# A change to a kernel

A Trainium2 kernel in raw Bass. Each change is traced through the code before it is run; then its result is given, and at the end why.

## The inputs

From the reference program:

~~~python
kernel_name = 'mk_xattn_ffn_d1_seqx_r4_b9a22c'
~~~

The reference program's inputs, by name, type and shape:

~~~text
x: float32 [4, 512, 512]
ctx_1024: float32 [4, 512, 256]
L0_xattn_Wq: float32 [512, 512]
L0_xattn_bq: float32 [512]
L0_xattn_Wk: float32 [256, 512]
L0_xattn_bk: float32 [512]
L0_xattn_Wv: float32 [256, 512]
L0_xattn_bv: float32 [512]
L0_xattn_Wkv_dca: float32 [256, 1024]
L0_xattn_bkv_dca: float32 [1024]
L0_xattn_qn_w: float32 [32]
L0_xattn_qn_b: float32 [32]
L0_xattn_kn_w: float32 [32]
L0_xattn_kn_b: float32 [32]
L0_xattn_kn_dca_w: float32 [32]
L0_xattn_kn_dca_b: float32 [32]
L0_xattn_Wo: float32 [512, 512]
L0_xattn_bo: float32 [512]
L0_ffn_lut: float32 [16]
L0_ffn_gate_idx: int32 [1376, 512]
L0_ffn_up_idx: int32 [1376, 512]
L0_ffn_down_idx: int32 [512, 1376]
~~~

## The kernel

This version passes the check below. Parts that the changes do not touch are left out, as marked.

~~~python
from contextlib import ExitStack
import concourse.bass as bass
from concourse import mybir
F32 = mybir.dt.float32
F16 = mybir.dt.float16
I32 = mybir.dt.int32
ALU = mybir.AluOpType
ACT = mybir.ActivationFunctionType
AX_X = mybir.AxisListType.X
AX_XY = mybir.AxisListType.XY
P = 128
B, S, D = 4, 512, 512
KD = 256
H, HD = 16, 32
DCA = 16
INTER = 1376
NLUT = 16
T = S // P
KQ, KC = D // P, KD // P
G = H * HD // P
HG = P // HD
NU = 2 * T
NQ = T * G
NS = 2 * NQ
NR = 2 * G * T
IT = -(-INTER // P)
LAST = INTER - (IT - 1) * P
WCOLS = 2 * KQ * INTER + IT * D
NCH = 3 * IT
NJ, NR4 = 4, 4
STAGES, EARLY = 4, 2
QK_SCALE = float(HD) ** -0.5
WS = 256.0
EPS_X, EPS_H = 1e-5, 1e-6
SQ = HD + 1
PARAMS = ("qw", "qb", "kw", "kb", "kw0", "kb0")
assert NJ * NR4 == NLUT and T == 4 and HG * HD == P
def block_at(it):
    return WCOLS if it == IT else it * (2 * KQ * P + D)
def gate_up_at(which, i, it):
    return block_at(it) + (which * KQ + i) * (P if it < IT - 1 else LAST)
def down_at(it):
    return block_at(it + 1) - D
CHUNKS = [span for it_ in range(IT) for span in (
    (block_at(it_), gate_up_at(1, 0, it_)), (gate_up_at(1, 0, it_), down_at(it_)), (down_at(it_), block_at(it_ + 1)))]
S_ONE = NU + 1
S_SHIFT = S_ONE + NS
S_TWO = S_SHIFT + 2
DOWN_PARTS = ((0, 2), (2, 4), (4, 6), (6, 8), (8, IT))
PIECES = ([(kind, it, half) for it in range(IT) for kind in ("gate", "up") for half in (0, 1)]
          + [("down", t, part) for t in range(T) for part in range(len(DOWN_PARTS))])
PER_SLOT = {2: 1, 3: 2, 4: 1, 5: 2, 6: 1, 7: 1, 8: 2}
PER_SLOT.update({S_ONE + m: 1 for m in range(NS)})
PER_SLOT.update({S_SHIFT: 4, S_SHIFT + 1: 2})
PER_SLOT.update({S_TWO + n_: 1 for n_ in range(G * T)})
FFN_FROM = {slot: sum(c for o, c in PER_SLOT.items() if o < slot) for slot in PER_SLOT}
assert sum(PER_SLOT.values()) == len(PIECES)
def pieces_in(slot):
    return PIECES[FFN_FROM[slot]:FFN_FROM[slot] + PER_SLOT[slot]] if slot in PER_SLOT else []
def slot_of(piece):
    return next(slot for slot in sorted(PER_SLOT) if piece in pieces_in(slot))
def later(slot, lag):
    return min(slot - (slot - S_ONE) % 2 + lag, S_SHIFT) if S_ONE <= slot < S_SHIFT else slot
TANH_AT = {it: later(slot_of(("gate", it, 1)), 1) for it in range(IT)}
USE_AT = {it: later(slot_of(("gate", it, 1)), 3) for it in range(IT)}
H_AT = {it: later(slot_of(("up", it, 1)), 3) for it in range(IT)}
H_AT[IT - 1] = S_SHIFT + 1
EVAC_AT = {t: slot_of(("down", t, len(DOWN_PARTS) - 1)) for t in range(T)}
LOOKUPS = {S_ONE + 2 * i + 1: 1 for i in range(NQ)}
LOOKUPS.update({S_SHIFT + 1: 1})
LOOKUPS.update({S_TWO + n_: 1 for n_ in range(G * T)})
LOOKUP_FROM = {slot: sum(c for o, c in LOOKUPS.items() if o < slot) for slot in LOOKUPS}
assert sum(LOOKUPS.values()) == NCH
def lookups_in(slot):
    return range(LOOKUP_FROM[slot], LOOKUP_FROM[slot] + LOOKUPS[slot]) if slot in LOOKUPS else ()
NORM_AT = {0: 0, 3: 1, 6: 2, 9: 3}
TURN_AT = {2: 0, 5: 1, 8: 2, 11: 3}
KEY_TILES = (1, 2, 3, 0)
def tile_of_unit(u):
    return u if u < T else KEY_TILES[u - T]
def nth(batch, per, k):
    base, ahead = batch
    return base * per + (ahead * per + k)
def xattn_ffn(nc, A, out):
    nc.disable_value_cache = True
    ctx = ExitStack()
    with ctx:
        def sb(name, shape, dt):
            return ctx.enter_context(nc.sbuf_tensor(name, shape, dt))
        wf_hi = sb("wf_hi", [P, WCOLS], F16)
        wf_lo = sb("wf_lo", [P, WCOLS], F16)
# ... lines 92 to 119 left out
        def cut(n):
            a = at[0]
            at[0] += n
            assert at[0] <= words, at[0]
            return arena[:, a:a + n]
        def tiles16(n):
            return [cut(n * S // 2).bitcast(F16).rearrange("p (k s) -> p k s", k=n) for _ in range(2)]
# ... lines 127 to 132 left out
        v_sb = cut(T * D).rearrange("p (t n) -> p t n", t=T)
        ctx_raw = arena[:, a_v:a_v + KC * S]
        a_p = at[0]
        probs = [cut(HG * S).rearrange("p (j s) -> p j s", j=HG) for _ in range(2)]
# ... lines 137 to 167 left out
        at[0] = a_xT2
        st_d = cut(KC * 2 * D).rearrange("p (k n) -> p k n", k=KC)
        assert at[0] <= a_aug
        at[0] = a_xT2
        st_o = cut(G * D)
        x_first = [xs[0], xs[1], x2[:, 0, :], x2[:, 1, :]]
        at[0] = a_x
        wide = lambda: cut(NR4 * 256).bitcast(F16)
        oh_late = [wide() for _ in range(2)]
        l_rep = [wide() for _ in range(2)]
        l_oh = [wide() for _ in range(2)] + oh_late
        ctx_first = cut(KC * S)
        assert at[0] <= a_s
        at[0] = a_s
        sum_q = cut(KQ * H).rearrange("p (k h) -> p k h", k=KQ)
        sum_b, sum_k = cut(H), cut(KC * H)
        sum_d = cut(KC * H).rearrange("p (k h) -> p k h", k=KC)
        sel_b = cut(4)
        bvm, bvd = cut(G), cut(G)
        st_b = cut(D)
        st_ln = cut(len(PARAMS) * HD).rearrange("p (n d) -> p n d", d=HD)
        sel_ln = cut(len(PARAMS) * HD).rearrange("p (n d) -> p n d", d=HD)
        STEP = block_at(1)
        c_at = WCOLS - D
        i_at = c_at - STAGES * 2 * STEP
        l_idx = [wf_lo[:, i_at + i * 2 * STEP:i_at + (i + 1) * 2 * STEP].bitcast(I32) for i in range(STAGES)]
        l_c = [wf_lo[:, c_at + i * P:c_at + (i + 1) * P].rearrange("p (q k) -> p q k", q=NJ) for i in range(2)]
        l_small = wf_lo[:, c_at + 2 * P:WCOLS].bitcast(F32)
        eye4, eye4b = l_small[:, 0:32], l_small[:, 32:64]
        lut_w, lut_l, l_j = (l_small[:, 64 + 4 * i:68 + 4 * i] for i in range(3))
        lut_h = l_small[:, 76:78].bitcast(F16)
        assert i_at >= 0
        ps = ctx.enter_context(nc.psum_tensor("ps", [P, 8, 512], F32))
        SC, VB, TB, AB, FB = 0, 0, 2, 4, 6
        XB = AB + 1
        LB2 = (TB, TB + 1, FB, FB + 1)
        LB0 = (VB, VB + 1, TB, TB + 1)
        ps16 = lambda bank: ps[:, bank, :].bitcast(F16)
        pair_bank = lambda m: SC + 2 * (m % 3)
        proj_bank = lambda u, first: AB + (u % 4 if first else (u + 1) % 2)
        names = """wq_in0 wq_in1 wq_in2 wq_in3 wk_in wv_in wd_in wo_in bias_in ln_in bv_in lut_in idx_in0 idx_in1 idx_in2 idx_in3
            idx_16 rep_in0 rep_in1
            ident_set eye_set caug_zero ind_set selb_set sel_set pat_set pool_chain dve_chain lut_ready j_set pick_set par_set bvs_set
            wq_sum wq_cent wq_hi wq_lo wk_sum wk_cent wk_hi wk_lo wv_hi wv_lo wd_sum wd_cent wd_hi wd_lo wo_hi wo_lo
            b_sum b_cent b_hi b_lo
            sq_eps oh_set oh_used l_out
            x_in0 x_in1 x_in2 x_in3 ctx_in res_in0 res_in1 res_in2 res_in3 out_stored0 out_stored1 out_stored2 out_stored3
            cT_hi cT_lo c0_zero c0_set
            stat1 mean1 var1 rstd1 xn1 ps1 hi1 lo1 st1 xt1 stat2 mean2 var2 rstd2 xn2 ps2 hi2 lo2 st2 xt2
            proj_done v_done v_evac sq_set hsum_set hrstd_set qn_set tr_ps tr_hi tr_lo
            S_done max_set S_exp dca_max sd_set ed_set den_set ln_set shift_set c_hi c_set aug_ps aug_set
            ST_done probs_set pv_done aT_hi aT_lo wo_done x2_set
            gate_done up_done tanh_set gate_used h_set h_hi h_lo down_done down_evac""".split() + [f"idx_out{it}" for it in range(IT)]
        s = {n: ctx.enter_context(nc.semaphore(n)) for n in names}
        heads = lambda a: a.rearrange("p (h d) -> p h d", d=HD)
        rows = lambda it: P if it < IT - 1 else LAST
        row = lambda name, lo, hi: A[name][lo:hi].rearrange("(o n) -> o n", o=1)
        idx16 = nc.dram_tensor("idx16", (P, WCOLS), F16, kind="Internal").ap()
        block = ctx.enter_context(nc.Block())
        @block.sync
        def _(sp):
            def load_x(t, src, dst):
                sp.dma_start(dst, src).then_inc(s[f"x_in{t}"], 16)
            flat = A["x"].rearrange("b s n -> (b s n)")
            flat_out = out.rearrange("b s n -> (b s n)")
            tile_of = lambda a, first: a[bass.ds(first, P * D)].rearrange("(p n) -> p n", n=D)
            xaddr = lambda base, ahead, t: base * (S * D) + (ahead * (S * D) + t * (P * D))
            def load_idx(it):
                if it >= STAGES:
                    sp.wait_ge(s["idx_16"], it - STAGES + 1)
                m = rows(it)
                gate_up = A["idx"][:, 0:2 * KQ * INTER].rearrange("p (i n) -> p i n", i=2 * KQ)[:, :, it * P:it * P + m]
                down = A["idx"][:, 2 * KQ * INTER + it * D:2 * KQ * INTER + (it + 1) * D]
                dst = l_idx[it % STAGES]
                sp.dma_start(dst[:, 0:2 * KQ * m].rearrange("p (i n) -> p i n", i=2 * KQ), gate_up).then_inc(s[f"idx_in{it % STAGES}"], 16)
                sp.dma_start(dst[:, 2 * KQ * m:2 * KQ * m + D], down).then_inc(s[f"idx_in{it % STAGES}"], 16)
            def store_idx(it):
                cols = slice(block_at(it), block_at(it + 1))
                sp.wait_ge(s["idx_16"], it + 1)
                sp.dma_start(idx16[:, cols], wf_hi[:, cols]).then_inc(s[f"idx_out{it}"], 16)
                if it + STAGES < IT:
                    load_idx(it + STAGES)
            def load_rep(c):
                lo, hi = CHUNKS[c]
                if c % 3 == 0:
                    sp.wait_ge(s[f"idx_out{c // 3}"], 16)
                if c >= 2:
                    sp.wait_ge(s["oh_set"], NJ * (c - 1))
                src = idx16[:, lo:hi].rearrange("(g k) n -> k g n", g=NR4)
                for r in range(NR4):
                    dst = l_rep[c % 2][r * 32:(r + 1) * 32, 0:NR4 * (hi - lo)].rearrange("p (g n) -> p g n", g=NR4)
                    sp.dma_start(dst, src).then_inc(s[f"rep_in{c % 2}"], 16)
# ... lines 260 to 268 left out
            sp.dma_start(st_kv[1].rearrange("p (k n) -> p k n", k=KC), by_chunk("Wv")).then_inc(s["wv_in"], 16)
            sp.dma_start(ctx_first.rearrange("p (k n) -> p k n", k=KC),
                         A["ctxT"][0].rearrange("(k p) n -> p k n", p=P)).then_inc(s["ctx_in"], 16)
            sp.dma_start(st_d, by_chunk("Wkv_dca")).then_inc(s["wd_in"], 16)
# ... lines 273 to 284 left out
            def staged(kind, t, bt):
                sp.wait_ge(s[f"hi{kind}"], (nth(bt, T, t + 1)))
                sp.wait_ge(s[f"st{kind}"], (nth((bt[0], bt[1] - 1) if kind == 1 else bt, T, t + 1)))
            def turn(kind, t):
                st, dst = (x_st, xT) if kind == 1 else (x2_st, xT2)
                for i in range(2):
                    sp.dma_start_transpose(dst[i][:, :, t * P:(t + 1) * P], st[i][t]).then_inc(s[f"xt{kind}"], 16)
# ... lines 292 to 304 left out
            def residual_row(b):
                return A["x"][bass.ds(b, 1)].rearrange("a (t p) n -> p (a t) n", p=P)
            def load_residual(t, src):
                sp.dma_start(x2[:, t, :], src[:, t, :]).then_inc(s[f"res_in{t}"], 16)
            sp.wait_ge(s["oh_used"], NJ * NCH)
            first = residual_row(0)
            for t in range(T):
                load_residual(t, first)
            def load_context(b, done):
                sp.wait_ge(s["pv_done"], done)
                sp.dma_start(ctx_raw.rearrange("p (k n) -> p k n", k=KC),
                             A["ctxT"][bass.ds(b, 1)].rearrange("a (k p) n -> p (a k) n", p=P)).then_inc(s["ctx_in"], 16)
            load_context(1, G * T)
            def store(f, t):
                dst = tile_of(flat_out, (xaddr(f, 0, t)))
                sp.wait_ge(s["down_evac"], (f * T + (t + 1)))
                sp.dma_start(dst, x2[:, t, :]).then_inc(s[f"out_stored{t}"], 16)
            def replace(f, t, src):
                store(f, t)
                sp.wait_ge(s[f"out_stored{t}"], f * 16 + 16)
                load_residual(t, src)
# ... lines 326 to 355 left out
        def _(pool):
            n = [0]
            turns = [0]
            def take_wait():
                turns[0] = turns[0] % 4 + 1
                pool.tensor_tensor(idle[:, turns[0]:turns[0] + 1], mhalf[:, 0:1], mhalf[:, 0:1], ALU.mult)
            def link(ins):
                n[0] += 1
                ins.then_inc(s["pool_chain"], 1)
                pool.wait_ge(s["pool_chain"], n[0])
# ... lines 366 to 394 left out
            def convert(it):
                lo, hi = block_at(it), block_at(it + 1)
                pool.wait_ge(s[f"idx_in{it % STAGES}"], 32 * (it // STAGES + 1))
                pool.tensor_copy(wf_hi[:, lo:hi], l_idx[it % STAGES][:, 0:hi - lo]).then_inc(s["idx_16"], 1)
            def lookup_constants():
                pool.wait_ge(s["lut_in"], 16 * NR4)
                link(pool.tensor_scalar(lut_w, lut_w, WS, 0.0, ALU.mult, ALU.add))
                link(pool.tensor_scalar(lut_h, lut_w, 1.0, 0.0, ALU.mult, ALU.add))
                link(pool.tensor_tensor(lut_l, lut_w, lut_h, ALU.subtract))
                eyes = eye4.unsqueeze(1).to_broadcast([P, NJ, 32])
                pool.tensor_tensor(l_c[0], eyes, lut_h.unsqueeze(2).to_broadcast([P, NJ, 32]), ALU.mult)
                pool.tensor_tensor(l_c[1], eyes, lut_l.unsqueeze(2).to_broadcast([P, NJ, 32]), ALU.mult).then_inc(s["lut_ready"], 1)
            def shift_patterns():
                pool.wait_ge(s["ind_set"], 1)
                pool.tensor_copy(patT[:, 1, :, :], ind[:, :, 0:1].to_broadcast([P, G, P]))
                pool.tensor_copy(patT[:, 0, :, 0:DCA], ind[:, :, 1:2].to_broadcast([P, G, DCA]))
                pool.tensor_copy(patT[:, 0, :, DCA:P], ind[:, :, 0:1].to_broadcast([P, G, P - DCA])).then_inc(s["pat_set"], 1)
            def split_h(f, it):
                m = rows(it)
                pool.wait_ge(s["h_set"], nth(f, IT, it + 1))
                take_wait()
                pool.tensor_scalar(hT[0][0:m, it, :], sg[it % 2][0:m, :], 1.0, 0.0, ALU.mult, ALU.add).then_inc(s["h_hi"], 1)
                pool.wait_ge(s["h_hi"], nth(f, IT, it + 1))
                pool.tensor_tensor(hT[1][0:m, it, :], sg[it % 2][0:m, :], hT[0][0:m, it, :], ALU.subtract).then_inc(s["h_lo"], 1)
            def norm(kind, t, bt):
                i = t % 2
                pool.wait_ge(s[f"var{kind}"], nth(bt, T, t + 1))
                pool.tensor_tensor(xrstd[:, kind - 1, i:i + 1], xvar[:, kind - 1, i:i + 1], mhalf[:, 0:1],
                                   ALU.pow).then_inc(s[f"rstd{kind}"], 1)
            def values_low():
                pool.wait_ge(s["wv_hi"], 1)
                link(pool.tensor_scalar(st_kv[1], st_kv[1], WS, 0.0, ALU.mult, ALU.add))
                pool.tensor_tensor(wv[1][:, :, :].rearrange("p k n -> p (k n)"), st_kv[1],
                                   wv[0][:, :, :].rearrange("p k n -> p (k n)"), ALU.subtract).then_inc(s["wv_lo"], 1)
# ... lines 429 to 441 left out
            def tail(b):
                for t in range(T):
                    norm(2, t, b)
            def core(a, before, between, nxt, prev):
                def rstd(u):
                    pool.wait_ge(s["hsum_set"], nth(a, NU, u + 1))
                    if u >= 2:
                        pool.wait_ge(s["qn_set"], nth(a, NU, u - 1))
                    pool.tensor_tensor(hrstd[:, u % 2, :], hvar[:, u % 2, :], mhalf[:, :], ALU.pow).then_inc(s["hrstd_set"], 1)
                rstd(0)
                if prev is None:
                    norm(1, 3, a)
                else:
                    rstd(1)
                    tail(prev)
                for u in range(NU + 1):
                    before(u)
                    if u + 1 < NU and (u or prev is None):
                        rstd(u + 1)
                    if u == 2:
# ... lines 462 to 466 left out
                for n_ in range(G * T):
                    if nxt is not None and n_ in NORM_AT:
                        norm(1, NORM_AT[n_], nxt)
                    before(S_TWO + n_)
# ... lines 471 to 478 left out
            def prepare(slot):
                if 4 <= slot < 4 + EARLY:
                    convert(slot - 4)
                if slot == S_ONE + 2:
                    shift_patterns()
                if S_ONE <= slot < S_ONE + IT - EARLY:
                    convert(EARLY + slot - S_ONE)
            core((0, 0), nothing, prepare, (0, 1), None)
            def ffn_of(f):
                def between(slot):
                    for it in range(IT):
                        if H_AT[it] == slot:
                            split_h(f, it)
                return between
# ... lines 493 to 499 left out
        def _(act):
# ... lines 501 to 504 left out
            def lookup_out(c):
                lo, hi = CHUNKS[c]
                act.wait_ge(s["oh_used"], NJ * (c + 1))
                if lo < i_at <= hi - 1 or (c == 0 and i_at == 0):
                    act.wait_ge(s["idx_16"], IT)
                act.activation(wf_hi[:, lo:hi], ps[:, FB, 0:hi - lo], ACT.Copy)
                act.activation(wf_lo[:, lo:hi], ps[:, FB + 1, 0:hi - lo], ACT.Copy).then_inc(s["l_out"], 1)
            def tanh(f, it):
                m = rows(it)
                act.wait_ge(s["gate_done"], nth(f, IT, it + 1))
                if it >= 2:
                    act.wait_ge(s["h_lo"], nth(f, IT, it - 1))
                act.activation(sg[it % 2][0:m, :], ps[0:m, FB, :], ACT.Tanh, scale=0.5 / WS).then_inc(s["tanh_set"], 1)
            def turn(kind, t, bank):
                act.wait_ge(s[f"ps{kind}"], t + 1)
                act.activation((xT if kind == 1 else xT2)[0][:, :, t * P:(t + 1) * P],
                               ps[:, bank, :].rearrange("p (k s) -> p k s", k=KQ), ACT.Copy).then_inc(s[f"hi{kind}"], 1)
            def stage(kind, t, bt):
                act.wait_ge(s[f"xn{kind}"], nth(bt, T, t + 1))
                src, st = (xs[t % 2], x_st) if kind == 1 else (ln2[t], x2_st)
                act.activation(st[0][t], src, ACT.Copy).then_inc(s[f"hi{kind}"], 1)
            def context_hi(bt, raw):
                act.wait_ge(s["ctx_in"], nth(bt, 16, 16))
                act.activation(cT[0].rearrange("p k s -> p (k s)"), raw, ACT.Copy).then_inc(s["cT_hi"], 1)
            def tail(b):
                for t in range(T):
                    stage(2, t, b)
            def square(a, u, first):
                act.wait_ge(s["proj_done"], nth(a, NU, u + 1))
                if u >= 2:
                    act.wait_ge(s["hsum_set"], nth(a, NU, u - 1))
                act.activation(sqs[u % 2][:, :, 0:HD], heads(ps[:, proj_bank(u, first), :]), ACT.Square, scale=float(HD) ** -0.5).then_inc(s["sq_set"], 1)
            def core(a, between, nxt, prev):
                def values(t):
                    act.wait_ge(s["v_done"], nth(a, T, t + 1))
                    act.activation(v_sb[:, KEY_TILES[t], :], ps[:, VB + t % 2, :], ACT.Copy, scale=1.0 / WS).then_inc(s["v_evac"], 1)
                def rescale(u):
                    t, dst = tile_of_unit(u), (qT if u < T else kT)[0]
                    act.wait_ge(s["tr_ps"], nth(a, NU, u + 1))
                    if u >= 2:
                        act.wait_ge(s["tr_lo"], nth(a, NU, u - 1))
                    src = ps[:, TB + u % 2, :].rearrange("p (g s) -> p g s", g=G)
                    y = ys[u % 2].rearrange("p (g s) -> p g s", g=G)
                    parts = [(0, P, 0 if u < T else 2)] if u < T or t else [(0, DCA, 4), (DCA, P, 2)]
                    for lo, hi, w in parts:
                        act.activation(y[:, :, lo:hi], src[:, :, lo:hi], ACT.Identity, scale=par[:, w:w + 1], bias=par[:, w + 1:w + 2])
                    for lo, hi, w in parts:
                        last = act.activation(dst[:, :, t * P + lo:t * P + hi], src[:, :, lo:hi], ACT.Identity,
                                              scale=par[:, w:w + 1], bias=par[:, w + 1:w + 2])
                    last.then_inc(s["tr_hi"], 1)
                if prev is not None:
                    square(a, 0, False)
                    square(a, 1, False)
                    tail(prev)
                context_hi(a, ctx_first if prev is None else ctx_raw)
                if prev is None:
                    act.wait_ge(s["par_set"], 1)
                    act.wait_ge(s["bvs_set"], 1)
                for u in range(NU + 1):
                    if 1 <= u < NU - 1:
                        square(a, u + 1, prev is None)
                    if T <= u + 1 < NU:
                        values(u + 1 - T)
                    if u:
                        rescale(u - 1)
                    between(u)
                for m in range(NS):
                    t, p = divmod(m, H // 2)
                    act.wait_ge(s["max_set"], nth(a, NS, m + 1))
                    for j in range(2):
                        h = 2 * p + j
                        sc = ps[:, pair_bank(m) + j, DCA:S]
                        last = act.activation(sc, sc, ACT.Exp, bias=nmax[:, 0, t, h:h + 1], accum_out=den[:, 0, t, h:h + 1])
                    last.then_inc(s["S_exp"], 1)
                    if p == 3 and t:
                        dca_exp(a, t - 1)
                    between(S_ONE + m)
                dca_exp(a, T - 1)
                between(S_SHIFT)
                act.wait_ge(s["S_exp"], nth(a, NS, NS))
                act.activation(warm[:, :], sqs[0][:, 0, HD:SQ], ACT.Ln)
                act.wait_ge(s["den_set"], nth(a, T, T))
                dfl = den[:, :, :, :].rearrange("p a t h -> p (a t h)")
                act.activation(dfl, dfl, ACT.Ln).then_inc(s["ln_set"], 1)
                between(S_SHIFT + 1)
                def attn_hi(g):
                    act.wait_ge(s["pv_done"], nth(a, G * T, T * (g + 1)))
                    act.activation(aT[0][g], ps[:, AB, :], ACT.Identity, bias=bvs[:, g:g + 1]).then_inc(s["aT_hi"], 1)
                for n_ in range(G * T):
                    for p in range(2):
                        r = 2 * n_ + p
                        act.wait_ge(s["ST_done"], nth(a, NR, r + 1))
                        if p == 0 and n_ >= 2:
                            act.wait_ge(s["pv_done"], nth(a, G * T, n_ - 1))
                        bank = SC + 2 * p
                        act.activation(probs[n_ % 2][:, 2 * p:2 * p + 2, :], ps[:, bank:bank + 2, :], ACT.Exp).then_inc(s["probs_set"], 1)
                        if p == 0 and n_ and n_ % T == 0:
                            attn_hi(n_ // T - 1)
                    if nxt is not None and n_ in TURN_AT:
                        stage(1, TURN_AT[n_], nxt)
                    between(S_TWO + n_)
                attn_hi(G - 1)
            def dca_exp(a, t):
                act.wait_ge(s["sd_set"], nth(a, T, t + 1))
                part = sd[:, t * H:(t + 1) * H, :].rearrange("p r k -> p (r k)")
                act.activation(part, part, ACT.Exp).then_inc(s["ed_set"], 1)
            fl = lambda a: a[:, :, :].rearrange("p k n -> p (k n)")
            def query_hi(k):
                act.wait_ge(s["wq_cent"], k + 1)
                act.activation(wq[0][:, k, :], st_q[:, k, :], ACT.Copy, scale=WS).then_inc(s["wq_hi"], 1)
# ... lines 615 to 644 left out
            def ffn_of(f):
                def between(slot):
                    for it in range(IT):
                        if TANH_AT[it] == slot:
                            tanh(f, it)
                return between
# ... lines 651 to 658 left out
        def _(dve):
            n = [0]
            def take_wait():
                dve.memset(idle[:, 0:1], 0.0)
            def link(ins):
                n[0] += 1
                ins.then_inc(s["dve_chain"], 1)
                dve.wait_ge(s["dve_chain"], n[0])
# ... lines 667 to 678 left out
            def use_gate(f, it):
                m = rows(it)
                g = sg[it % 2][0:m, :]
                dve.wait_ge(s["tanh_set"], nth(f, IT, it + 1))
                dve.scalar_tensor_tensor(out=g, in0=g, scalar=1.0, in1=ps[0:m, FB, :], op0=ALU.add, op1=ALU.mult)\
                    .then_inc(s["gate_used"], 1)
            def use_up(f, it):
                m = rows(it)
                g = sg[it % 2][0:m, :]
                dve.wait_ge(s["gate_used"], nth(f, IT, it + 1))
                dve.wait_ge(s["up_done"], nth(f, IT, it + 1))
                dve.scalar_tensor_tensor(out=g, in0=g, scalar=0.5 / (WS * WS), in1=ps[0:m, FB + 1, :], op0=ALU.mult,
                                         op1=ALU.mult).then_inc(s["h_set"], 1)
            def use_down(f, t):
                dve.wait_ge(s["down_done"], nth(f, T, t + 1))
                dve.scalar_tensor_tensor(out=x2[:, t, :], in0=ps[:, FB + t % 2, :], scalar=1.0 / WS, in1=x2[:, t, :],
                                         op0=ALU.mult, op1=ALU.add).then_inc(s["down_evac"], 1)
            def moments(kind, t, bt, src):
                i, kk = t % 2, kind - 1
                if kind == 1:
                    dve.wait_ge(s[f"x_in{t}"], nth(bt, 16, 16))
                else:
                    dve.wait_ge(s["x2_set"], nth(bt, T, t + 1))
                if t >= 2:
                    dve.wait_ge(s[f"xn{kind}"], nth(bt, T, t - 1))
                dve.bn_stats(stat[:, kk, i, :], src).then_inc(s[f"stat{kind}"], 1)
                dve.wait_ge(s[f"stat{kind}"], nth(bt, T, t + 1))
                take_wait()
                dve.bn_aggr(mv[:, kk, i, :], stat[:, kk, i, :]).then_inc(s[f"mean{kind}"], 1)
                dve.wait_ge(s[f"mean{kind}"], nth(bt, T, t + 1))
                dve.tensor_scalar(xvar[:, kk, i:i + 1], mv[:, kk, i, 1:2], EPS_X, None, ALU.add).then_inc(s[f"var{kind}"], 1)
            def standardise(kind, t, bt, src, dst):
                i, kk = t % 2, kind - 1
                dve.wait_ge(s[f"rstd{kind}"], nth(bt, T, t + 1))
                dve.tensor_scalar(dst, src, mv[:, kk, i, 0:1], xrstd[:, kk, i:i + 1], ALU.subtract, ALU.mult)\
                   .then_inc(s[f"xn{kind}"], 1)
            def norm(kind, t, bt):
                src, dst = (xs[t % 2], xs[t % 2]) if kind == 1 else (x2[:, t, :], ln2[t])
                moments(kind, t, bt, src)
                standardise(kind, t, bt, src, dst)
            def stage(kind, t, bt):
                staged = (bt[0], bt[1] - 1) if kind == 1 else bt
                dve.wait_ge(s[f"hi{kind}"], nth(bt, T, t + 1))
                src, st = (xs[t % 2], x_st) if kind == 1 else (ln2[t], x2_st)
                dve.tensor_tensor(st[1][t], src, st[0][t], ALU.subtract).then_inc(s[f"st{kind}"], 1)
            def turn(kind, t, bt, bank):
                dve.wait_ge(s[f"hi{kind}"], nth(bt, T, t + 1))
                cols = slice(t * P, (t + 1) * P)
                x_ = xT if kind == 1 else xT2
                dve.tensor_tensor(x_[1][:, :, cols], ps[:, bank, :].rearrange("p (k s) -> p k s", k=KQ),
                                  x_[0][:, :, cols], ALU.subtract).then_inc(s[f"lo{kind}"], 1)
            def residual(t, bt):
                dve.wait_ge(s[f"res_in{t}"], nth(bt, 16, 16))
                dve.wait_ge(s["wo_done"], nth(bt, T, t + 1))
                dve.scalar_tensor_tensor(out=x2[:, t, :], in0=ps[:, VB + t % 2, :], scalar=1.0 / WS, in1=x2[:, t, :],
                                         op0=ALU.mult, op1=ALU.add).then_inc(s["x2_set"], 1)
            def context_lo(bt, raw):
                fc = lambda a_: a_.rearrange("p k s -> p (k s)")
                dve.wait_ge(s["cT_hi"], nth(bt, 1, 1))
                dve.tensor_tensor(fc(cT[1]), raw, fc(cT[0]), ALU.subtract).then_inc(s["cT_lo"], 1)
            def tail(b):
                for t in range(T):
                    residual(t, b)
                    norm(2, t, b)
            def variance(a, u):
                i = u % 2
                dve.wait_ge(s["sq_set"], nth(a, NU, u + 1))
                if u >= 2:
                    dve.wait_ge(s["hrstd_set"], nth(a, NU, u - 1))
                dve.tensor_reduce(hvar[:, i, :], sqs[i], AX_X, ALU.add).then_inc(s["hsum_set"], 1)
            def normalise(a, u, first):
                dve.wait_ge(s["hrstd_set"], nth(a, NU, u + 1))
                if u >= 2:
                    dve.wait_ge(s["tr_ps"], nth(a, NU, u - 1))
                dve.tensor_tensor(heads(qn[u % 2]), heads(ps[:, proj_bank(u, first), :]),
                                  hrstd[:, u % 2, :].unsqueeze(2).to_broadcast([P, H, HD]), ALU.mult).then_inc(s["qn_set"], 1)
            def core(a, between, nxt, prev):
                def low_half(u):
                    t = tile_of_unit(u)
                    cols = slice(t * P, (t + 1) * P)
                    dst = qT if u < T else kT
                    dve.wait_ge(s["tr_hi"], nth(a, NU, u + 1))
                    dve.tensor_tensor(dst[1][:, :, cols], ys[u % 2].rearrange("p (g s) -> p g s", g=G), dst[0][:, :, cols],
                                      ALU.subtract).then_inc(s["tr_lo"], 1)
                dca = lambda t: sd[:, t * H:(t + 1) * H, :]
                def dca_top(t):
                    if t < T - 1:
                        dve.wait_ge(s["max_set"], nth(a, NS, (t + 1) * H // 2))
                    else:
                        dve.wait_ge(s["max_set"], nth(a, NS, NS))
                    dve.tensor_reduce(nmax[:, 1, t, :], dca(t), AX_X, ALU.max, negate=True).then_inc(s["dca_max"], 1)
                def dca_shift(t):
                    dve.wait_ge(s["dca_max"], nth(a, T, t + 1))
                    dve.tensor_tensor(dca(t), dca(t), nmax[:, 1, t, :].unsqueeze(2).to_broadcast([P, H, DCA]), ALU.add).then_inc(s["sd_set"], 1)
                def dca_sum(t):
                    dve.wait_ge(s["ed_set"], nth(a, T, t + 1))
                    dve.tensor_reduce(den[:, 1, t, :], dca(t), AX_X, ALU.add).then_inc(s["den_set"], 1)
                if prev is not None:
                    variance(a, 0)
                    variance(a, 1)
                    for t in range(T):
                        residual(t, prev)
                        moments(2, t, prev, x2[:, t, :])
                        if t:
                            stage(2, t - 1, prev)
                        standardise(2, t, prev, x2[:, t, :], ln2[t])
                        if t < 2:
                            normalise(a, t, False)
                    stage(2, T - 1, prev)
                for u in range(NU + 1):
                    if 1 <= u < NU - 1:
                        variance(a, u + 1)
                    if (1 if prev is None else 2) <= u < NU:
                        normalise(a, u, prev is None)
                    if u:
                        low_half(u - 1)
                    between(u)
                    if u == 0:
                        context_lo(a, ctx_first if prev is None else ctx_raw)
                for m in range(NS):
                    t, p = divmod(m, H // 2)
                    dve.wait_ge(s["S_done"], nth(a, NS, m + 1))
                    sc = ps[:, pair_bank(m):pair_bank(m) + 2, :]
                    dve.tensor_reduce(nmax[:, 0, t, 2 * p:2 * p + 2], sc[:, :, DCA:S], AX_X, ALU.max, negate=True)
                    dve.tensor_copy(sd[:, t * H + 2 * p:t * H + 2 * p + 2, :], sc[:, :, 0:DCA]).then_inc(s["max_set"], 1)
                    if t and p == 0:
                        dca_top(t - 1)
                    if t and p == 1:
                        dca_shift(t - 1)
                    if t and p == 5:
                        dca_sum(t - 1)
                    between(S_ONE + m)
                dca_top(T - 1)
                dca_shift(T - 1)
                dca_sum(T - 1)
                between(S_SHIFT)
                dve.wait_ge(s["ln_set"], nth(a, 1, 1))
                fs = lambda a_: a_[:, :, :, :].rearrange("p a t h -> p (a t h)")
                by_row = lambda a_, w: a_[:, w, :, :].rearrange("p t (g j) -> p t j g", j=HG)
                dve.tensor_tensor(fs(shift), fs(nmax), fs(den), ALU.subtract).then_inc(s["shift_set"], 1)
                for w in range(2):
                    last = dve.tensor_tensor(caug[:, :, :, 0:G, w, 0], by_row(nmax, w), by_row(den, w), ALU.subtract)
                last.then_inc(s["c_hi"], 1)
                dve.wait_ge(s["shift_set"], nth(a, 1, 1))
                dve.wait_ge(s["c_hi"], nth(a, 1, 1))
                for w in range(2):
                    last = dve.tensor_tensor(caug[:, :, :, 0:G, w, 1], by_row(shift, w), caug[:, :, :, 0:G, w, 0], ALU.subtract)
                last.then_inc(s["c_set"], 1)
                dve.wait_ge(s["aug_ps"], nth(a, 1, 1))
                dve.tensor_copy(caugT, ps16(XB)[:, 0:S]).then_inc(s["aug_set"], 1)
                between(S_SHIFT + 1)
                def attn_lo(g):
                    dve.wait_ge(s["aT_hi"], nth(a, G, g + 1))
                    dve.scalar_tensor_tensor(out=aT[1][g], in0=ps[:, AB, :], scalar=bvs[:, g:g + 1], in1=aT[0][g],
                                             op0=ALU.add, op1=ALU.subtract).then_inc(s["aT_lo"], 1)
                for n_ in range(G * T):
                    if n_ and n_ % T == 0:
                        attn_lo(n_ // T - 1)
                    if nxt is not None:
                        if n_ in NORM_AT:
                            norm(1, NORM_AT[n_], nxt)
# ... lines 840 to 844 left out
            def low(dst, src, hi):
                return dve.scalar_tensor_tensor(out=dst, in0=src, scalar=WS, in1=hi, op0=ALU.mult, op1=ALU.subtract)
# ... lines 847 to 856 left out
            def query_sums(k):
                dve.wait_ge(s[f"wq_in{k}"], 16)
                dve.tensor_reduce(sum_q[:, k, :], heads(st_q[:, k, :]), AX_X, ALU.add).then_inc(s["wq_sum"], 1)
            def query_centre(k):
                dve.wait_ge(s["wq_sum"], k + 1)
                dve.scalar_tensor_tensor(out=heads(st_q[:, k, :]), in0=spread(sum_q[:, k, :]), scalar=-1.0 / HD, in1=heads(st_q[:, k, :]),
                                         op0=ALU.mult, op1=ALU.add).then_inc(s["wq_cent"], 1)
            def query_low(k):
                dve.wait_ge(s["wq_hi"], k + 1)
                low(wq[1][:, k, :], st_q[:, k, :], wq[0][:, k, :]).then_inc(s["wq_lo"], 1)
            first = (0, 0)
            moments(1, 0, first, x_first[0])
            query_sums(0)
            standardise(1, 0, first, x_first[0], x_first[0])
            query_centre(0)
            query_sums(1)
            moments(1, 1, first, x_first[1])
            query_centre(1)
            query_low(0)
            query_sums(2)
            standardise(1, 1, first, x_first[1], x_first[1])
            query_centre(2)
            query_low(1)
            turn(1, 0, first, LB0[0])
            query_sums(3)
            dve.wait_ge(s["bias_in"], 16 * 7)
# ... lines 883 to 887 left out
            query_low(2)
            turn(1, 1, first, LB0[1])
            query_low(3)
            dve.wait_ge(s["b_hi"], 1)
# ... lines 892 to 894 left out
            key = st_kv[0].rearrange("p (h d) -> p h d", d=HD)
            moments(1, 2, first, x_first[2])
            variance(first, 0)
            standardise(1, 2, first, x_first[2], x_first[2])
            dve.wait_ge(s["wk_in"], 16)
            dve.tensor_reduce(sum_k, key, AX_X, ALU.add).then_inc(s["wk_sum"], 1)
            moments(1, 3, first, x_first[3])
            variance(first, 1)
            turn(1, 2, first, LB0[2])
            dve.wait_ge(s["wk_sum"], 1)
            dve.scalar_tensor_tensor(out=key, in0=spread(sum_k), scalar=-1.0 / HD, in1=key, op0=ALU.mult, op1=ALU.add).then_inc(s["wk_cent"], 1)
            standardise(1, 3, first, x_first[3], x_first[3])
            normalise(first, 0, True)
            dve.wait_ge(s["ln_in"], 16 * len(PARAMS))
            dve.wait_ge(s["eye_set"], 2)
# ... lines 910 to 912 left out
            dve.tensor_scalar(par[:, 0:2], par[:, 0:2], QK_SCALE, None, ALU.mult).then_inc(s["par_set"], 1)
            turn(1, 3, first, LB0[3])
            dve.wait_ge(s["wk_hi"], 1)
            low(fl(wk[1]), st_kv[0], fl(wk[0])).then_inc(s["wk_lo"], 1)
            dve.wait_ge(s["caug_zero"], 1)
            def prepare(slot):
# ... lines 919 to 937 left out
                for c in lookups_in(slot):
                    one_hot(c)
            core(first, prepare, (0, 1), None)
            def ffn_of(f):
                def between(slot):
                    for it in range(IT):
                        if USE_AT[it] == slot:
                            use_gate(f, it)
                        if H_AT[it] == slot:
                            use_up(f, it)
                    for t in range(T):
                        if EVAC_AT[t] == slot:
                            use_down(f, t)
                return between
# ... lines 952 to 963 left out
        def _(pe):
            pe.wait_ge(s["ident_set"], 3)
            def product(dst, terms, first=True, stop=True):
                todo = []
                for lhs, rhs in terms:
                    if isinstance(lhs, list):
                        todo += [(lhs[0], rhs[0]), (lhs[0], rhs[1]), (lhs[1], rhs[0])]
                    else:
                        todo.append((lhs, rhs))
                for i, (l, r) in enumerate(todo):
                    last = pe.matmul(dst, l, r, start=(first and i == 0), stop=(stop and i == len(todo) - 1))
                return last
            both = lambda f: [f(0), f(1)]
            def ffn(f, piece, last_batch=False):
                wf = (wf_hi, wf_lo)
                kind, a, part = piece
                if kind == "down":
                    lo, hi = DOWN_PARTS[part]
                    if a == 0:
                        pe.wait_ge(s["h_lo"], nth(f, IT, hi))
                    if part == 0:
                        if a == 0:
                            pe.wait_ge(s["gate_used"], nth(f, IT, IT))
                        elif a == 1:
                            pe.wait_ge(s["h_set"], nth(f, IT, IT))
                        else:
                            pe.wait_ge(s["down_evac"], nth(f, T, a - 1))
                    last = product(ps[:, FB + a % 2, :],
                                   [(both(lambda a_: hT[a_][0:rows(i), i, a * P:(a + 1) * P]),
                                     both(lambda a_: wf[a_][0:rows(i), down_at(i):down_at(i) + D])) for i in range(lo, hi)],
                                   lo == 0, hi == IT)
                    if hi == IT:
                        last.then_inc(s["down_done"], 1)
                    return
                m = rows(a)
                o, used, done = (0, "gate_used", "gate_done") if kind == "gate" else (1, "h_set", "up_done")
                if a == 0 and kind == "gate" and part == 0:
                    if last_batch:
                        pe.wait_ge(s["lo2"], T)
                    else:
                        pe.wait_ge(s["xt2"], nth(f, 32 * T, 32 * T))
                if a and part == 0:
                    pe.wait_ge(s[used], nth(f, IT, a))
                last = product(ps[0:m, FB + o, :],
                               [(both(lambda a_: wf[a_][:, gate_up_at(o, i, a):gate_up_at(o, i, a) + m]),
                                 both(lambda a_: xT2[a_][:, i, :])) for i in range(2 * part, 2 * part + 2)], part == 0, part == 1)
                if part:
                    last.then_inc(s[done], 1)
            def look_up(c):
                lo, hi = CHUNKS[c]
                w = hi - lo
                pe.wait_ge(*((s["l_out"], c) if c else (s["lut_ready"], 1)))
                for q in range(NJ):
                    pe.wait_ge(s["oh_set"], NJ * c + q + 1)
                    for a_ in range(2):
                        for g in range(NR4):
                            last = pe.matmul(ps[g * 32:(g + 1) * 32, FB + a_, 0:w], l_c[a_][:, q, :], l_oh[q][:, g * w:(g + 1) * w],
                                             start=(q == 0), stop=(q == NJ - 1), tile_position=(0, g * 32))
                    last.then_inc(s["oh_used"], 1)
            def turn(kind, t, bt, bank, src):
                pe.wait_ge(s[f"xn{kind}"], nth(bt, T, t + 1))
                for k in range(KQ):
                    last = pe.transpose(ps[:, bank, k * P:(k + 1) * P], src[:, k * P:(k + 1) * P], ident[:, :])
                last.then_inc(s[f"ps{kind}"], 1)
            def tail(b):
                pe.wait_ge(s["aT_lo"], nth(b, G, G))
                for t in range(T):
                    if t >= 2:
                        pe.wait_ge(s["x2_set"], nth(b, T, t - 1))
                    product(ps[:, VB + t % 2, :],
                            [(both(lambda a_: aT[a_][g][:, t * P:(t + 1) * P]), both(lambda a_: wo[a_][:, g, :])) for g in range(G)]
                            + [(sel["o"][:, :], b16[:, :])]).then_inc(s["wo_done"], 1)
            def core(a, between, nxt, prev):
                def project(u):
                    t = tile_of_unit(u)
                    cols = slice(t * P, (t + 1) * P)
                    if prev is None:
                        if u >= 4:
                            pe.wait_ge(s["qn_set"], nth(a, NU, u - 3))
                    elif u >= 2:
                        pe.wait_ge(s["qn_set"], nth(a, NU, u - 1))
                    elif u == 1:
                        pe.wait_ge(s["aT_lo"], nth(prev, G, G))
                    if u < T:
                        pe.wait_ge(*((s["lo1"], t + 1) if prev is None else (s["xt1"], nth(a, 32 * T, 0))))
                        for i in range(KQ):
                            if prev is None and u == 0:
                                pe.wait_ge(s["wq_lo"], i + 1)
                            product(ps[:, proj_bank(u, prev is None), :], [(both(lambda a_: xT[a_][:, i, cols]), both(lambda a_: wq[a_][:, i, :]))], i == 0, False)
                        if prev is None and u == 0:
                            pe.wait_ge(s["b_lo"], 2)
                            pe.wait_ge(s["sel_set"], 1)
                        product(ps[:, proj_bank(u, prev is None), :], [(sel["q"][:, :], b16[:, :])], False, True).then_inc(s["proj_done"], 1)
                        return
                    i_ = u - T
                    if i_ == 0:
                        pe.wait_ge(s["cT_lo"], nth(a, 1, 1))
                        if prev is None:
                            pe.wait_ge(s["wk_lo"], 1)
                            pe.wait_ge(s["wv_lo"], 1)
                    if t == 0:
                        pe.wait_ge(s["c0_set"], nth(a, 1, 1))
                        if prev is None:
                            pe.wait_ge(s["wd_lo"], 1)
                        main, dca = c0["m"], c0["d"]
                        keys = [(both(lambda a_: main[a_][:, i, :]), both(lambda a_: wk[a_][:, i, :])) for i in range(KC)]
                        keys += [(both(lambda a_: dca[a_][:, i, :]), both(lambda a_: wd[a_][:, i, 0:D])) for i in range(KC)]
                        keys += [(sel["m"][:, :], b16[:, :]), (sel["d"][:, :], b16[:, :])]
                        vals = [(both(lambda a_: main[a_][:, i, :]), both(lambda a_: wv[a_][:, i, :])) for i in range(KC)]
                        vals += [(both(lambda a_: dca[a_][:, i, :]), both(lambda a_: wd[a_][:, i, D:2 * D])) for i in range(KC)]
                    else:
                        keys = [(both(lambda a_: cT[a_][:, i, cols]), both(lambda a_: wk[a_][:, i, :])) for i in range(KC)]
                        keys += [(sel["k"][:, :], b16[:, :])]
                        vals = [(both(lambda a_: cT[a_][:, i, cols]), both(lambda a_: wv[a_][:, i, :])) for i in range(KC)]
                    product(ps[:, proj_bank(u, prev is None), :], keys).then_inc(s["proj_done"], 1)
                    if i_ >= 2:
                        pe.wait_ge(s["v_evac"], nth(a, T, i_ - 1))
                    product(ps[:, VB + i_ % 2, :], vals).then_inc(s["v_done"], 1)
                def turn_heads(u):
                    pe.wait_ge(s["qn_set"], nth(a, NU, u + 1))
                    if u >= 2:
                        pe.wait_ge(s["tr_hi"], nth(a, NU, u - 1))
                    for g in range(G):
                        last = pe.transpose(ps[:, TB + u % 2, g * P:(g + 1) * P], qn[u % 2][:, g * P:(g + 1) * P], ident[:, :])
                    last.then_inc(s["tr_ps"], 1)
                project(0)
                project(1)
                if prev is None:
                    turn(1, 2, a, LB0[2], x_first[2])
                else:
                    tail(prev)
                for u in range(NU + 1):
                    if 1 <= u < NU - 1:
                        project(u + 1)
                    if u == 1 and prev is None:
                        turn(1, 3, a, LB0[3], x_first[3])
                    if u:
                        turn_heads(u - 1)
                    between(u)
                of_head = lambda j: slice(j * HD, (j + 1) * HD)
                def scores(m):
                    t, g = divmod(m // 2, G)
                    cols = slice(t * P, (t + 1) * P)
                    if m >= 2:
                        pe.wait_ge(s["S_exp"], nth(a, NS, m - 1))
                    for k, (x_, y_) in enumerate(((0, 0), (0, 1), (1, 0))):
                        for j in range(HG):
                            last = pe.matmul(ps[:, pair_bank(m + j // 2) + j % 2, :], qT[x_][of_head(j), g, cols], kT[y_][of_head(j), g, :],
                                             start=(k == 0), stop=(k == 2))
                            if k == 2 and j % 2:
                                last.then_inc(s["S_done"], 1)
                pe.wait_ge(s["tr_lo"], nth(a, NU, NU))
                pe.wait_ge(s["v_evac"], nth(a, T, T))
                for m in range(0, NS, 2):
                    scores(m)
                    between(S_ONE + m)
                    between(S_ONE + m + 1)
# ... lines 1121 to 1127 left out
                def scores_t(n_):
# ... lines 1129 to 1135 left out
                    if n_ == 0:
                        pe.wait_ge(s["aug_set"], nth(a, 1, 1))
                        if prev is None:
                            pe.wait_ge(s["pat_set"], 1)
                    for j in range(HG):
# ... lines 1141 to 1143 left out
                def weigh_values(n_):
                    g, kt = divmod(n_, T)
                    pe.wait_ge(s["probs_set"], nth(a, NR, 2 * n_ + 2))
                    if kt == 0 and g >= 1:
                        pe.wait_ge(s["aT_lo"], nth(a, G, g))
                    for j in range(HG):
                        h = g * HG + j
                        last = pe.matmul(ps[j * HD:(j + 1) * HD, AB, :], v_sb[:, kt, h * HD:(h + 1) * HD], probs[n_ % 2][:, j, :],
                                         start=(kt == 0), stop=(kt == T - 1), tile_position=(0, j * HD))
                    last.then_inc(s["pv_done"], 1)
# ... lines 1154 to 1162 left out
            def prepare(slot):
                for c in lookups_in(slot):
                    if c:
                        look_up(c - 1)
# ... lines 1167 to 1170 left out
            def ffn_of(f):
                def between(slot):
                    for piece in pieces_in(slot):
                        ffn(f, piece)
                return between
# ... lines 1176 to 1183 left out
def kernel(**inputs):
# ... lines 1185 to 1190 left out
    def give(name, a):
        a = np.ascontiguousarray(a)
        arrays[f"in_{name}"] = a
        args[name] = nc.dram_tensor(f"in_{name}", a.shape, mybir.dt.from_np(a.dtype), kind="ExternalInput").ap()
# ... lines 1195 to 1209 left out
    out = nc.dram_tensor("out", (B, S, D), F32, kind="ExternalOutput").ap()
# ... lines 1211 to 1214 left out
~~~

## The check

Each version is built for the chip and then run in the instruction-level simulator with its race detector on. The run must end, and the outputs must be finite and agree with the reference within bounds. A version can fail by a data race, a semaphore race, a deadlock, NaN or inf, wrong values, a read of memory that it has not written, or a refusal by the build. The simulator fills memory that was never written with NaN and refuses most reads of bytes that still belong to an earlier tile. The race detector takes semaphore waits and drains, with what follows from them, as order. Queue order serves between TensorE's matmuls and transposes, except in the row-tile case below; on another engine it does not order a compute instruction's write after an earlier compute instruction's read, whatever the distance. It also counts as data races, when nothing orders them, two engines on one PSUM bank and 32-partition quadrant, reads included; two matmuls from different row tiles of one tiling mode into one bank and quadrant; and two Pool instructions in which different Q7 cores both read or both write the same 16 partitions, the cores being counted from each operand's start partition. A wait on an engine's compute instruction covers its earlier compute instructions. Most reads of SBUF or PSUM bytes last written under another tensor's name are refused, padding included.

## Change 1, to the kernel above

~~~diff
--- before.py
+++ after.py
@@ -49,7 +49,7 @@
 DOWN_PARTS = ((0, 2), (2, 4), (4, 6), (6, 8), (8, IT))
 PIECES = ([(kind, it, half) for it in range(IT) for kind in ("gate", "up") for half in (0, 1)]
           + [("down", t, part) for t in range(T) for part in range(len(DOWN_PARTS))])
-PER_SLOT = {2: 1, 3: 2, 4: 1, 5: 2, 6: 1, 7: 1, 8: 2}
+PER_SLOT = {3: 2, 4: 2, 5: 2, 6: 1, 7: 1, 8: 2}
 PER_SLOT.update({S_ONE + m: 1 for m in range(NS)})
 PER_SLOT.update({S_SHIFT: 4, S_SHIFT + 1: 2})
 PER_SLOT.update({S_TWO + n_: 1 for n_ in range(G * T)})
@@ -204,7 +204,7 @@
         LB0 = (VB, VB + 1, TB, TB + 1)
         ps16 = lambda bank: ps[:, bank, :].bitcast(F16)
         pair_bank = lambda m: SC + 2 * (m % 3)
-        proj_bank = lambda u, first: AB + (u % 4 if first else (u + 1) % 2)
+        proj_bank = lambda u, first: AB + (u % 4 if first else (1, 0, 2, 3, 1, 0, 1, 0)[u])
         names = """wq_in0 wq_in1 wq_in2 wq_in3 wk_in wv_in wd_in wo_in bias_in ln_in bv_in lut_in idx_in0 idx_in1 idx_in2 idx_in3
             idx_16 rep_in0 rep_in1
             ident_set eye_set caug_zero ind_set selb_set sel_set pat_set pool_chain dve_chain lut_ready j_set pick_set par_set bvs_set
@@ -555,8 +555,9 @@
                 if prev is not None:
                     square(a, 0, False)
                     square(a, 1, False)
+                context_hi(a, ctx_first if prev is None else ctx_raw)
+                if prev is not None:
                     tail(prev)
-                context_hi(a, ctx_first if prev is None else ctx_raw)
                 if prev is None:
                     act.wait_ge(s["par_set"], 1)
                     act.wait_ge(s["bvs_set"], 1)
@@ -781,6 +782,8 @@
                         moments(2, t, prev, x2[:, t, :])
                         if t:
                             stage(2, t - 1, prev)
+                        else:
+                            context_lo(a, ctx_raw)
                         standardise(2, t, prev, x2[:, t, :], ln2[t])
                         if t < 2:
                             normalise(a, t, False)
@@ -793,8 +796,8 @@
                     if u:
                         low_half(u - 1)
                     between(u)
-                    if u == 0:
-                        context_lo(a, ctx_first if prev is None else ctx_raw)
+                    if u == 0 and prev is None:
+                        context_lo(a, ctx_first)
                 for m in range(NS):
                     t, p = divmod(m, H // 2)
                     dve.wait_ge(s["S_done"], nth(a, NS, m + 1))
@@ -1002,8 +1005,11 @@
                         pe.wait_ge(s["lo2"], T)
                     else:
                         pe.wait_ge(s["xt2"], nth(f, 32 * T, 32 * T))
-                if a and part == 0:
-                    pe.wait_ge(s[used], nth(f, IT, a))
+                if part == 0:
+                    if a:
+                        pe.wait_ge(s[used], nth(f, IT, a))
+                    elif not last_batch:
+                        pe.wait_ge(s["qn_set"], nth((f[0], f[1] + 1), NU, 3 + o))
                 last = product(ps[0:m, FB + o, :],
                                [(both(lambda a_: wf[a_][:, gate_up_at(o, i, a):gate_up_at(o, i, a) + m]),
                                  both(lambda a_: xT2[a_][:, i, :])) for i in range(2 * part, 2 * part + 2)], part == 0, part == 1)
@@ -1040,8 +1046,11 @@
                     if prev is None:
                         if u >= 4:
                             pe.wait_ge(s["qn_set"], nth(a, NU, u - 3))
+                    elif u >= 4:
+                        pe.wait_ge(s["qn_set"], nth(a, NU, u - 3 if u < 6 else u - 1))
                     elif u >= 2:
-                        pe.wait_ge(s["qn_set"], nth(a, NU, u - 1))
+                        if nth(prev, T, 0):
+                            pe.wait_ge(s["down_evac"], nth(prev, T, 0))
                     elif u == 1:
                         pe.wait_ge(s["aT_lo"], nth(prev, G, G))
                     if u < T:
@@ -1078,6 +1087,8 @@
                     product(ps[:, proj_bank(u, prev is None), :], keys).then_inc(s["proj_done"], 1)
                     if i_ >= 2:
                         pe.wait_ge(s["v_evac"], nth(a, T, i_ - 1))
+                    elif prev is not None:
+                        pe.wait_ge(s["x2_set"], nth(prev, T, 3 + i_))
                     product(ps[:, VB + i_ % 2, :], vals).then_inc(s["v_done"], 1)
                 def turn_heads(u):
                     pe.wait_ge(s["qn_set"], nth(a, NU, u + 1))
~~~

### Trace

1. The diff, in order.
- `PER_SLOT` drops slot 2, and slot 4 goes from 1 piece to 2.
- `proj_bank` for later batches maps u=0..7 to banks 5, 4, 6, 7, 5, 4, 5, 4. It was 5, 4, 5, 4 and so on.
- ACT `context_hi` moves ahead of `tail(prev)`.
- DVE `context_lo` moves into the residual loop after `moments(2, 0)`. The slot-0 call stays for the first batch only.
- PE `ffn` adds a `qn_set` wait for tile 0.
- PE `project` relaxes its `qn_set` waits and adds `down_evac`.
- PE values for i_=0,1 wait on `x2_set`.

2. `PER_SLOT` totals. The old early sum is 1+2+1+2+1+1+2 = 10 and the new one is 2+2+2+1+1+2 = 10. The assertion against `len(PIECES)` holds, and slots from S_ONE on keep their pieces. New pieces: slot 3 has gate 0 halves 0 and 1, slot 4 has up 0 halves 0 and 1, slot 5 has gate 1, slots 6 and 7 have up 1, slot 8 has gate 2. `TANH_AT[0]` and `USE_AT[0]` are 3 and `H_AT[0]` is 4, as before. Tile 1 is unchanged too.

3. Banks 4 and 5 between projections. u=4 writes bank 5, last read by u=0; its wait is `qn_set` 1 for this batch (u-3). u=5 writes bank 4 after `qn_set` 2, when u=1 has been normalised. u=6 writes bank 5 after `qn_set` 5 (u=4 done), and u=7 writes bank 4 after 6. Does `qn_set` also cover the ACT `square` read? `normalise` waits on `hrstd_set`, which waits on `hsum_set`, which waits on `sq_set`. That chain covers both readers of the bank.

4. Banks 6 and 7: does u=2 or u=3 overwrite a down product not yet evacuated? In core(a) the interleaved FFN is that of prev; the one before has made `down_evac` reach prev*T. The wait is `nth(prev, T, 0)`, exactly that number. `use_down` reads banks 6 and 7 last, and the earlier tanh and gate reads precede it by the gate and down waits.

5. With prev = (0,0) the value is 0 and the wait is skipped. The last users are then the lookups: `lookup_out` reads FB and FB+1 on ACT. The end of ACT's `prepare` is not printed, so the last lookup may follow `attn_hi(G - 1)`, and `aT_lo` alone may not cover it. PE reaches `project(2)` only after `tail(prev)`, whose t=3 trip waits for `x2_set` 2. That comes from `residual(1)`, which DVE issues after `variance(a, 0)` waited for `sq_set`, an ACT increment in core(a). It also follows `context_lo`'s wait on `cT_hi`. ACT's earlier lookups are covered, provided they stand before core(a), as the first core's work must.

6. Gate and up tile 0 against the projections. Gate writes bank 6 after `qn_set` 3 of batch f+1, so u=2 is finished. Up has o=1, hence bank 7 after `qn_set` 4, so u=3 is finished. f unpacks in `nth` as a pair, so `f[0], f[1] + 1` is well formed. The last batch has no projections beside it and keeps `lo2`.

7. Values into banks 0 and 1. Formerly `project(4)` waited for `qn_set` 3, after every residual on DVE; now it waits for only 1. Is the bank of `wo` t=2 still being read? i_=0 writes VB+0 and waits for `x2_set` 3, which is `residual(2)`. i_=1 writes VB+1 and waits for 4, `residual(3)`. Each is the last reader of its bank. From i_=2 on, `v_evac` holds.

8. Circular waits, slot by slot.
- PE before the loop: `project(0)`, `project(1)`, `tail`. `tail` needs `x2_set` 2, so DVE must pass `context_lo`, so ACT must pass `context_hi`, which needs `ctx_in`.
- ACT before that needs only `proj_done` 1 and 2, already issued by PE.
- `normalise(a, 0)` needs `hrstd_set` 1. Pool runs `rstd(0)` and `rstd(1)` before its tail, fed by the two variances.
- Slot 3: PE `project(4)`, `turn_heads(2)`, then gate 0. DVE `variance(4)` needs `sq_set` 5, which comes from `project(4)`; `low_half(2)` needs `turn_heads(2)`; `use_gate` follows.
- Slot 4: `project(5)`, `turn_heads(3)` and up 0 precede DVE's `use_up`.
- Slot 5: `project(6)` waits for `qn_set` 5 from `normalise(4)`, which stands before `use_up` in DVE slot 4.
- The xt2 wait at slot 3 depends on staging done before the unit loops. No cycle appears.

9. `ctx_in` is now needed before ACT stages the tail. If SP issued a later context load only after waiting on `hi2` of the same tail, this would lock. The printed part issues `load_context(1, G * T)` right after the first residual loads, needing only `pv_done`. Later issues are in lines 326 to 355, left out, and cannot be decided. Residual loads for the same tail are also needed ahead of `hi2`, but that says nothing certain about the context.

10. cT and ctx_raw. The cT write comes after `ctx_in`, issued after `pv_done` of the whole previous core, so PE's earlier reads of cT are finished. `ctx_raw` overlies `v_sb`. ACT `values(0)` writes v_sb tile 1 after `v_done` 1, and PE issued that product after `cT_lo`, so `context_lo` has read first. The DVE count of `cT_lo` stays one per batch: the else branch is only under prev not None, and the slot-0 call needs prev None.

11. What else changed for cT? It is now written while PE may still read aT and before ln2 is made. Whether cT shares arena bytes with those is set in lines left out. `split_context` is hidden as well; it might read `ctx_raw` on Pool. c0 feeds F16 matmuls as hi/lo pairs, so a source in cT is likelier, but no printed line shows it.

12. `if nth(prev, T, 0):` is plain for integers. If prev's base is a register expression, truth testing depends on the builder, and the Trainium skill does not say. A true result would give at worst a wait for 0, harmless.

13. Weighing. Each removed wait has a printed substitute with the right count. The riskiest new access is `project(2)` writing bank 6, closed by `down_evac` at prev*T and, for the first pass, by `x2_set` reached through ACT's `sq_set`. Remaining doubts sit in unseen lines: the order of context loads, overlays of cT, the expression truth test. The forecast is a pass.

Verdict before the run: it passes the check (chance of passing: 77 in 100).

### Result

The version passed the check. It also gave the right result on a Trainium2 chip.

## Why change 1 passed

A near version failed with a data race:

~~~text
PsumBankConflict: PSUM bank conflict (core 0): PE WRITE(ps) and the earlier DVE READ(ps) both use PSUM bank 0, partitions 0-31, and nothing orders them: the earlier instruction is DVE instruction #356 and engine PE is only synchronized with DVE instructions through #355.
[cut]
~~~

From that version to this one:

~~~diff
--- before.py
+++ after.py
@@ -1088,4 +1088,6 @@
                     if i_ >= 2:
                         pe.wait_ge(s["v_evac"], nth(a, T, i_ - 1))
+                    elif prev is not None:
+                        pe.wait_ge(s["x2_set"], nth(prev, T, 3 + i_))
                     product(ps[:, VB + i_ % 2, :], vals).then_inc(s["v_done"], 1)
                 def turn_heads(u):
~~~

The change gives later batches four projection banks, so `project(4)` need no longer wait for `qn_set` 3. That wait had a second effect: `normalise(a, 2)` follows all four `residual` calls on DVE, so it also protected banks 0 and 1. Its new count is 1. The old slot 2 also held a gate piece whose `xt2` wait stood before `project(4)`; the new `PER_SLOT` moves that piece to slot 3, after it. Before `project(4)`, PE has passed `turn_heads(1)`, which waits for `qn_set` 2, and that increment comes from `normalise(a, 1)`. The next DVE instruction is `residual(2)`, reading `ps[:, VB + t % 2, :]`, bank 0.

The first values product writes `ps[:, VB + i_ % 2, :]`, also bank 0. In this version `pe.wait_ge(s["x2_set"], nth(prev, T, 3 + i_))` holds it for 3, which is `residual(2)`. The second product waits for 4, `residual(3)`, the last reader of bank 1. From i_=2 on, `v_evac` orders the writes.

The near version lacks only that `elif`. Its message names a PE write and an earlier DVE read on bank 0, with PE synchronized only through #355 and the reader being #356. The pair is likely `normalise(a, 1)` and `residual(2)`. The rule, that two engines on one PSUM bank and quadrant need an order, is in the message. The Trainium skill's PSUM page calls such an overlap a hardware error.

The trace in hindsight. The forecast was right. Step 7 decided it: it saw `project(4)` drop from `qn_set` 3 to 1, named bank 0 and bank 1, and closed them with `x2_set` 3 and 4. It did not add that `turn_heads(1)` already brings PE to `qn_set` 2, which is where the near version's order ends. Step 13 named `project(2)` on bank 6 as the riskiest access, while the near run broke at the bank 0 access of step 7.

Steps 9, 10 and 11 rested partly on left-out lines: later context loads, the start of `ctx_raw`, and what cT overlies. Step 12 left the truth test open. The pass shows no deadlock or reported race from these in the simulator, and the chip run gave the right result.

To carry over. When extra PSUM banks let a wait be relaxed, list every other buffer the old wait covered through the other engine's queue, here the residual reads of banks 0 and 1 ahead of `normalise(a, 2)`, and check that each later write is still ordered by a wait with the right count, its own or an earlier one.
